# Adaptive-LN attention and MoE kernel: routing side work moved to PSUM banks 4 and 5, and slot-table scatters spread over five periods across the batch-loop edge

A Trainium2 kernel in raw Bass, reviewed for correctness before it was run.

## The reference

~~~python
import numpy as np
import jax
import jax.numpy as jnp
def _softmax(x, axis=-1):
    return jax.nn.softmax(x, axis=axis)
def _gelu(x):
    return jax.nn.gelu(x, approximate=True)
def _silu(x):
    return jax.nn.silu(x)
def _sigmoid(x):
    return jax.nn.sigmoid(x)
def _layernorm(x, axis=-1, eps=1e-05):
    m = jnp.mean(x, axis=axis, keepdims=True)
    v = jnp.var(x, axis=axis, keepdims=True)
    return (x - m) / jnp.sqrt(v + eps)
def _scatter_add(tgt, idx, src, axis=0):
    return tgt.at[idx].add(src)
def _segment_sum(src, seg, n):
    return jax.ops.segment_sum(src, seg, n)
kernel_name = 'mk_adaln_d1_jaxref_r8_e7a46e'
def setup_inputs(seed: int=0):
    np.random.seed(seed)
    _w = jnp.asarray
    def _L0_attn_setup():
        import jax, jax.numpy as jnp
        import numpy as np
        B, T, D_MODEL = (2, 256, 256)
        N_HEADS, D_HEAD = (16, 128)
        MAX_SEQ_LEN = 256
        LOGIT_SOFTCAP = 50.0
        EPS = 1e-06
        def precompute_rope(dim, max_seq_len, theta=10000.0):
            freqs = 1.0 / theta ** (np.arange(0, dim, 2, dtype=np.float32) / dim)
            t = np.arange(max_seq_len, dtype=np.float32)
            angles = np.outer(t, freqs)
            return (jnp.asarray(np.cos(angles)), jnp.asarray(np.sin(angles)))
        def rmsnorm(x, w):
            return x * jax.lax.rsqrt(jnp.mean(x * x, axis=-1, keepdims=True) + EPS) * w
        def apply_rope(x, cos, sin):
            n = x.shape[1]
            x1, x2 = (x[..., ::2], x[..., 1::2])
            c = cos[:n][None, :, None, :]
            s = sin[:n][None, :, None, :]
            out = jnp.stack([x1 * c - x2 * s, x1 * s + x2 * c], axis=-1)
            return out.reshape(x.shape)
        key = jax.random.key(seed)
        ks = jax.random.split(key, 6)
        x = jax.random.normal(ks[0], (B, T, D_MODEL), dtype=jnp.float32)
        wq = 0.02 * jax.random.normal(ks[1], (N_HEADS * D_HEAD, D_MODEL), dtype=jnp.float32)
        wk = 0.02 * jax.random.normal(ks[2], (N_HEADS * D_HEAD, D_MODEL), dtype=jnp.float32)
        wv = 0.02 * jax.random.normal(ks[3], (N_HEADS * D_HEAD, D_MODEL), dtype=jnp.float32)
        wo = 0.02 * jax.random.normal(ks[4], (D_MODEL, N_HEADS * D_HEAD), dtype=jnp.float32)
        q_norm_w = jnp.ones((D_HEAD,), dtype=jnp.float32)
        k_norm_w = jnp.ones((D_HEAD,), dtype=jnp.float32)
        rope_cos, rope_sin = precompute_rope(D_HEAD, MAX_SEQ_LEN)
        return {'x': x, 'wq': wq, 'wk': wk, 'wv': wv, 'wo': wo, 'q_norm_w': q_norm_w, 'k_norm_w': k_norm_w, 'rope_cos': rope_cos, 'rope_sin': rope_sin}
    _L0_attn_in = _L0_attn_setup()
    def _L0_ffn_setup():
        import jax, jax.numpy as jnp
        import numpy as np
        TOP_K = 6
        N_GROUP = 8
        TOPK_GROUP = 3
        CAPACITY = 96
        RSF = 1.0
        key = jax.random.key(seed)
        ks = jax.random.split(key, 8)
        B, S, H = (1, 512, 256)
        E, M = (64, 176)
        MS = 352
        sc = 0.02
        return {'hidden_states': jax.random.normal(ks[0], (B, S, H), jnp.float32), 'gate_weight': jax.random.normal(ks[1], (E, H), jnp.float32) * sc, 'Wg': jax.random.normal(ks[2], (E, M, H), jnp.float32) * sc, 'Wu': jax.random.normal(ks[3], (E, M, H), jnp.float32) * sc, 'Wd': jax.random.normal(ks[4], (E, H, M), jnp.float32) * sc, 'Sg': jax.random.normal(ks[5], (MS, H), jnp.float32) * sc, 'Su': jax.random.normal(ks[6], (MS, H), jnp.float32) * sc, 'Sd': jax.random.normal(ks[7], (H, MS), jnp.float32) * sc}
    _L0_ffn_in = _L0_ffn_setup()
    _L0_c = _w((lambda *s: np.random.randn(*s).astype(np.float32) * 0.05)(4, 256))
    _L0_wmod = _w((lambda *s: np.random.randn(*s).astype(np.float32) * 0.05)(256, 6 * 256) * 256 ** (-0.5))
    _d = {'L0_attn_x': _L0_attn_in['x'], 'L0_attn_wq': _L0_attn_in['wq'], 'L0_attn_wk': _L0_attn_in['wk'], 'L0_attn_wv': _L0_attn_in['wv'], 'L0_attn_wo': _L0_attn_in['wo'], 'L0_attn_q_norm_w': _L0_attn_in['q_norm_w'], 'L0_attn_k_norm_w': _L0_attn_in['k_norm_w'], 'L0_attn_rope_cos': _L0_attn_in['rope_cos'], 'L0_attn_rope_sin': _L0_attn_in['rope_sin'], 'L0_ffn_gate_weight': _L0_ffn_in['gate_weight'], 'L0_ffn_Wg': _L0_ffn_in['Wg'], 'L0_ffn_Wu': _L0_ffn_in['Wu'], 'L0_ffn_Wd': _L0_ffn_in['Wd'], 'L0_ffn_Sg': _L0_ffn_in['Sg'], 'L0_ffn_Su': _L0_ffn_in['Su'], 'L0_ffn_Sd': _L0_ffn_in['Sd'], 'L0_c': _L0_c, 'L0_wmod': _L0_wmod}
    _x0 = _d['L0_attn_x']
    _d['L0_attn_x'] = jax.random.normal(jax.random.fold_in(jax.random.key(seed), 1), (4, 512, 256), dtype=_x0.dtype)
    del _x0
    return _d
def reference(L0_attn_x, L0_attn_wq, L0_attn_wk, L0_attn_wv, L0_attn_wo, L0_attn_q_norm_w, L0_attn_k_norm_w, L0_attn_rope_cos, L0_attn_rope_sin, L0_ffn_gate_weight, L0_ffn_Wg, L0_ffn_Wu, L0_ffn_Wd, L0_ffn_Sg, L0_ffn_Su, L0_ffn_Sd, L0_c, L0_wmod):
    def _L0_attn_ref(x, wq, wk, wv, wo, q_norm_w, k_norm_w, rope_cos, rope_sin):
        import jax, jax.numpy as jnp
        import numpy as np
        B, T, D_MODEL = (2, 256, 256)
        N_HEADS, D_HEAD = (16, 128)
        MAX_SEQ_LEN = 256
        LOGIT_SOFTCAP = 50.0
        EPS = 1e-06
        def precompute_rope(dim, max_seq_len, theta=10000.0):
            freqs = 1.0 / theta ** (np.arange(0, dim, 2, dtype=np.float32) / dim)
            t = np.arange(max_seq_len, dtype=np.float32)
            angles = np.outer(t, freqs)
            return (jnp.asarray(np.cos(angles)), jnp.asarray(np.sin(angles)))
        def rmsnorm(x, w):
            return x * jax.lax.rsqrt(jnp.mean(x * x, axis=-1, keepdims=True) + EPS) * w
        def apply_rope(x, cos, sin):
            n = x.shape[1]
            x1, x2 = (x[..., ::2], x[..., 1::2])
            c = cos[:n][None, :, None, :]
            s = sin[:n][None, :, None, :]
            out = jnp.stack([x1 * c - x2 * s, x1 * s + x2 * c], axis=-1)
            return out.reshape(x.shape)
        Bx, Tx, _ = x.shape
        scale = D_HEAD ** (-0.5)
        q = (x @ wq.T).reshape(Bx, Tx, N_HEADS, D_HEAD).transpose(0, 2, 1, 3)
        k = (x @ wk.T).reshape(Bx, Tx, N_HEADS, D_HEAD).transpose(0, 2, 1, 3)
        v = (x @ wv.T).reshape(Bx, Tx, N_HEADS, D_HEAD).transpose(0, 2, 1, 3)
        q = rmsnorm(q, q_norm_w)
        k = rmsnorm(k, k_norm_w)
        q = apply_rope(q, rope_cos, rope_sin)
        k = apply_rope(k, rope_cos, rope_sin)
        scores = jnp.einsum('bhtd,bhsd->bhts', q, k) * scale
        scores = LOGIT_SOFTCAP * jnp.tanh(scores / LOGIT_SOFTCAP)
        mask = jnp.triu(jnp.ones((Tx, Tx), dtype=bool), k=1)
        scores = jnp.where(mask[None, None], -jnp.inf, scores)
        attn = jax.nn.softmax(scores, axis=-1)
        out = jnp.einsum('bhts,bhsd->bhtd', attn, v)
        out = out.transpose(0, 2, 1, 3).reshape(Bx, Tx, N_HEADS * D_HEAD)
        return out @ wo.T
    def _L0_ffn_ref(hidden_states, gate_weight, Wg, Wu, Wd, Sg, Su, Sd):
        import jax, jax.numpy as jnp
        import numpy as np
        TOP_K = 6
        N_GROUP = 8
        TOPK_GROUP = 3
        CAPACITY = 96
        RSF = 1.0
        B, S, H = hidden_states.shape
        E, M, _ = Wg.shape
        K, NG, TG, C = (TOP_K, N_GROUP, TOPK_GROUP, CAPACITY)
        x = hidden_states.reshape(-1, H)
        T = x.shape[0]
        logits = x.astype(jnp.float32) @ gate_weight.astype(jnp.float32).T
        scores = jax.nn.softmax(logits, axis=-1)
        group_scores = scores.reshape(T, NG, E // NG).max(axis=-1)
        _, gidx = jax.lax.top_k(group_scores, TG)
        gmask = jnp.zeros((T, NG), scores.dtype).at[jnp.arange(T)[:, None], gidx].set(1.0)
        smask = jnp.repeat(gmask, E // NG, axis=1)
        tmp_scores = jnp.where(smask > 0, scores, 0.0)
        topk_w, topk_i = jax.lax.top_k(tmp_scores, K)
        topk_w = topk_w * RSF
        flat = topk_i.reshape(-1)
        oh = jax.nn.one_hot(flat, E, dtype=jnp.int32)
        pos = jnp.sum(jnp.cumsum(oh, axis=0) * oh, axis=-1) - 1
        slot = flat * C + jnp.minimum(pos, C - 1)
        tok = jnp.arange(T * K) // K
        buf = jnp.zeros((E * C, H), x.dtype).at[slot].set(x[tok]).reshape(E, C, H)
        g = jnp.einsum('ech,emh->ecm', buf, Wg)
        u = jnp.einsum('ech,emh->ecm', buf, Wu)
        out = jnp.einsum('ecm,ehm->ech', jax.nn.silu(g) * u, Wd).reshape(E * C, H)
        yk = out[slot].reshape(T, K, H)
        y = jnp.sum(yk * topk_w[..., None].astype(yk.dtype), axis=1)
        shared = jax.nn.silu(x @ Sg.T) * (x @ Su.T) @ Sd.T
        return (y + shared).reshape(B, S, H)
    x = L0_attn_x
    mod = (_silu(L0_c) @ L0_wmod).reshape(L0_c.shape[0], 6, 1, -1)
    sa, ca, ga, sb, cb, gb = (mod[:, 0], mod[:, 1], mod[:, 2], mod[:, 3], mod[:, 4], mod[:, 5])
    ga = (2 * (ga >= 0) - 1) * jnp.maximum(jnp.abs(ga), 0.25)
    gb = (2 * (gb >= 0) - 1) * jnp.maximum(jnp.abs(gb), 0.25)
    h = _layernorm(x, axis=-1) * (1 + ca) + sa
    x = x + ga * _L0_attn_ref(h, L0_attn_wq, L0_attn_wk, L0_attn_wv, L0_attn_wo, L0_attn_q_norm_w, L0_attn_k_norm_w, L0_attn_rope_cos, L0_attn_rope_sin)
    h = _layernorm(x, axis=-1) * (1 + cb) + sb
    x = x + gb * _L0_ffn_ref(h, L0_ffn_gate_weight, L0_ffn_Wg, L0_ffn_Wu, L0_ffn_Wd, L0_ffn_Sg, L0_ffn_Su, L0_ffn_Sd)
    return x
_drawn_inputs = setup_inputs
def setup_inputs(seed=0):
    import zlib
    import numpy as np
    out = dict(_drawn_inputs(seed))
    spreads = {'L0_attn_q_norm_w': (1.0, 0.6), 'L0_attn_k_norm_w': (1.0, 0.6)}
    factors = {'L0_attn_wq': 5.729,
     'L0_attn_wk': 5.74,
     'L0_attn_wv': 4.396,
     'L0_attn_wo': 4.431,
     'L0_attn_rope_cos': 8.0,
     'L0_attn_rope_sin': 8.0,
     'L0_ffn_gate_weight': 8.0,
     'L0_ffn_Wg': 8.0,
     'L0_ffn_Wu': 8.0,
     'L0_ffn_Wd': 8.0,
     'L0_ffn_Sg': 8.0,
     'L0_ffn_Su': 8.0,
     'L0_ffn_Sd': 8.0,
     'L0_c': 4.101,
     'L0_wmod': 4.091}
    for name, (base, spread) in spreads.items():
        noise = np.random.default_rng([zlib.crc32(name.encode()), seed]).standard_normal(out[name].shape)
        drawn = base * np.exp(spread * noise) if base else spread * noise
        out[name] = jnp.asarray(drawn.astype(out[name].dtype))
    for name, factor in factors.items():
        out[name] = (out[name] * factor).astype(out[name].dtype)
    return out
~~~

## The kernel before

This version passed the check below.

Parts that the change does not touch are left out, as marked.

~~~python
from contextlib import ExitStack
import concourse.bass as bass
from concourse import mybir
F32 = mybir.dt.float32
I32 = mybir.dt.int32
U32 = mybir.dt.uint32
F32R = mybir.dt.float32r
ALU = mybir.AluOpType
ACT = mybir.ActivationFunctionType
X = mybir.AxisListType.X
P = 128
B, T, D = 4, 512, 256
TT = T // P
NT = B * TT
NTOK = B * T
KC = D // P
H, DH = 16, 128
CAP = 50.0
E, M = 64, 176
MC = 88
MS = 352
K, NG, GS, TG = 6, 8, 8, 3
C = 96
MSC = [(0, 128), (128, 128), (256, 96)]
OFF = [0, 512, 1024, 896]
PW = 1536
RING = 4
XR = 8
AHEAD = 7
SIDE = 12
STEPS = 45
NACC = 2
SKIP = 8192.0
NOTOK = 4096.0
def build(nc, x, wqkv, wo, qkw, cossin, ct, wmod, gate, sgu, sd, wgu, wd, out):
    with ExitStack() as ctx:
        def sb(name, shape, dt=F32):
            return ctx.enter_context(nc.sbuf_tensor(name, shape, dt))
        def sem(name):
            return ctx.enter_context(nc.semaphore(name))
        ps = ctx.enter_context(nc.psum_tensor("ps", [P, 8, 512], F32))
        h2_d = nc.dram_tensor("h2_rows", (NTOK, D), F32, kind="Internal").ap()
        tab_d = nc.dram_tensor("slot_table", (E * C, 2), F32, kind="Internal").ap()
        h2t_d = nc.dram_tensor("h2_transposed", (B, P, KC * T), F32, kind="Internal").ap()
        acc_d = [nc.dram_tensor(f"acc{a}", (NTOK, D), F32, kind="Internal").ap() for a in range(NACC)]
        o95_d = nc.dram_tensor("last_rows", (E, D), F32, kind="Internal").ap()
        xs = sb("xs", [P, NT, D])
# ... lines 48 to 184 left out
        def head(n):
            return n % H if isinstance(n, int) else n
        def some(count):
            return not (isinstance(count, int) and count <= 0)
        def has_before(b):
            return not (isinstance(b, int) and b == 0)
        def is_last(b):
            return isinstance(b, int) and b == B - 1
        def ln1(b):
            return 0 if isinstance(b, int) and b == 0 else 2 * b - 1
        def ln2(b):
            return 2 * B - 1 if is_last(b) else 2 * b + 2
        def vslot(n):
            return n % 4
        @block.sync
        def _(sp):
            sp.dma_start(cts[:], ct).then_inc(s["ld_c"], 16)
            xr, nf = x.rearrange("(i p) d -> p i d", p=P), 3
            sp.dma_start(xs[:, 0:TT, :], xr[:, 0:TT, :]).then_inc(s["ld_x0"], 16)
            sp.dma_start(wmods, wmod).then_inc(s["ld_wmod"], 16)
            sp.dma_start(wq[:, :, 0:nf, :], wqkv[:, :, 0:nf, :]).then_inc(s["ld_wq0"], 16)
            sp.dma_start(qkws[:], qkw).then_inc(s["ld_small"], 16)
            sp.dma_start(css[:], cossin).then_inc(s["ld_small"], 16)
            sp.dma_start(wq[:, :, nf:H, :], wqkv[:, :, nf:H, :]).then_inc(s["ld_wqkv"], 16)
            sp.dma_start(xs[:, TT:NT, :], xr[:, TT:NT, :]).then_inc(s["ld_x"], 16)
            sp.dma_start(wos[:], wo).then_inc(s["ld_wo"], 16)
            sp.dma_start(gates[:], gate).then_inc(s["ld_gate"], 16)
            for u in range(RING):
                sp.dma_start(wgus[:, u], wgu[u]).then_inc(w_in[u], 16)
                sp.dma_start(wds[:, u], wd[u]).then_inc(w_in[u], 16)
            sp.wait_ge(s["fills"], 2)
            sp.dma_start(tab_d.rearrange("(e s) c -> e (s c)", e=E), fill[:].rearrange("e s c -> e (s c)")).then_inc(s["tables"], 16)
            sp.wait_ge(s["zeros"], 1)
            for a in range(NACC):
                sp.dma_start(acc_d[a].rearrange("(i p) d -> p i d", p=P),
                             zrow[:].unsqueeze(1).to_broadcast([P, NT, D])).then_inc(s["tables"], 16)
            h2_rows = h2_d.rearrange("(b i p) d -> p b i d", b=B, p=P)
            sp.sem_inc(s["tab_free"], 1)
            with sp.Fori(0, B - 1) as b:
                sp.wait_ge(s["hmod"], 2 * b + 2)
                sp.dma_start(h2_rows[:, bass.ds(b, 1)].squeeze(1), xn[:]).then_inc(s["h2_out"], 16)
                sp.wait_ge(s["h2s_rdy"], b + 1)
                sp.dma_start(h2t_d[bass.ds(b, 1)].squeeze(0), h2s.rearrange("p k t -> p (k t)")).then_inc(s["h2t_out"], 16)
                sp.wait_ge(s["tabw"], 16 * TT * K * (b + 1))
                sp.sem_inc(s["tab_free"], 1)
            sp.wait_ge(s["hmod"], 2 * B)
            sp.dma_start(h2_rows[:, B - 1], xn[:]).then_inc(s["h2_out"], 16)
            sp.wait_ge(s["h2s_rdy"], B)
            sp.dma_start(h2t_d[B - 1], h2s.rearrange("p k t -> p (k t)")).then_inc(s["h2t_out"], 16)
            sp.wait_ge(s["logit_ps"], B)
            sp.wait_ge(s["h2t_out"], 16 * B)
            sp.dma_start(h2t.rearrange("p b k t -> p b (k t)"), h2t_d.rearrange("b p n -> p b n")).then_inc(s["ld_sh"], 16)
            sp.dma_start(sgus, sgu).then_inc(s["ld_sh"], 16)
            sp.dma_start(sds[:, 0:2, :], sd[0:2 * P, :].rearrange("(m p) d -> p m d", p=P)).then_inc(s["ld_sh"], 16)
            sp.dma_start(sds[0:MS - 2 * P, 2, :], sd[2 * P:MS, :]).then_inc(s["ld_sh"], 16)
            sp.wait_ge(s["lastp_rdy"], 2)
            sp.wait_ge(s["tables"], 16 * (1 + NACC))
            sp.wait_ge(s["tabw"], 16 * NT * K)
            sp.dma_start(tab_d.rearrange("(e s) c -> e s c", e=E)[:, C - 1, :], lastr).then_inc(s["last_out"], 16)
            sp.wait_ge(s["last_out"], 16)
            sp.dma_start(tabs.rearrange("e s c -> e (s c)"), tab_d.rearrange("(e s) c -> e (s c)", e=E)).then_inc(s["tabl"], 16)
            def gate_up(base, u):
                sp.wait_ge(s["gu_ps"], base + (u + 1))
                sp.dma_start(wgus[:, u], wgu[bass.ds(base + (RING + u), 1)].squeeze(0)).then_inc(w_in[u], 16)
            def last_row(base, u):
                sp.wait_ge(s["orow_rdy"], base + (u + 1))
                sp.dma_start(o95_d[bass.ds(base + u, 1)], orow[C - 1:C, u % RING, :]).then_inc(o95s[u % RING], 16)
            def down_and_row(base, u):
                sp.wait_ge(s["dn_ps"], base + (u + 1))
                sp.dma_start(wds[:, u % RING], wd[bass.ds(base + (RING + u), 1)].squeeze(0)).then_inc(w_in[u % RING], 16)
                last_row(base, u)
            for u in range(RING):
# ... lines 257 to 281 left out
        def _(pool):
# ... lines 283 to 297 left out
            pool.iota(iota8[:], pattern=[[1, NG]], base=0, channel_multiplier=0, allow_small_or_imprecise_dtypes=True).then_inc(s["consts"], 1)
            pool.iota(iotae[:], pattern=[[1, E]], base=0, channel_multiplier=0, allow_small_or_imprecise_dtypes=True).then_inc(s["consts"], 1)
            pool.iota(iota96[:], pattern=[[C, E]], base=0, channel_multiplier=0, allow_small_or_imprecise_dtypes=True).then_inc(s["consts"], 1)
            pool.iota(iotat[:], pattern=[[P, NT]], base=0, channel_multiplier=1, allow_small_or_imprecise_dtypes=True).then_inc(s["consts"], 1)
            pool.iota(iotat1[:], pattern=[[P, NT]], base=1, channel_multiplier=1, allow_small_or_imprecise_dtypes=True).then_inc(s["consts"], 1)
            def ln_rstd(l):
                pool.wait_ge(s["aggr"], TT * (l + 1))
                hold(3)
                pool.tensor_scalar(rstd[:], mv[:, :, 1], 1e-5, None, ALU.add).then_inc(s["var_eps"], 1)
                pool.wait_ge(s["var_eps"], l + 1)
                pool.tensor_tensor(rstd[:], rstd[:], neghalf[:, 0:TT], ALU.pow).then_inc(s["rstd_rdy"], 1)
            def norms(b, n):
                pool.wait_ge(s["ss_rdy"], cnt(b, n))
                hold(2)
                pool.tensor_scalar(rtmp[:], ss[:], 1.0 / DH, 1e-6, ALU.mult, ALU.add).then_inc(s["r_tmp"], 1)
                pool.wait_ge(s["r_tmp"], cnt(b, n))
                pool.tensor_tensor(rn[:, bass.ds(head(n), 1), :].squeeze(1), rtmp[:], neghalf[:], ALU.pow).then_inc(s["r_rdy"], 1)
            def mask(b, n):
                pool.wait_ge(s["expd"], cnt(b, n))
# ... lines 317 to 321 left out
                pool.affine_select(out=d, in_=d, compare_op=ALU.is_ge, fill=0.0, base=0,
                                   pattern=[[1, P]], channel_multiplier=-1).then_inc(s["p_rdy"], 1)
            def table(ks):
                for i, k in ks:
                    pool.indirect_dma_start(tab_d, bass.IndirectOffsetOnAxis(ap=sloti[:, i * K + k:i * K + k + 1], axis=0),
                                            pair[:, i, k, :], None, bounds_check=E * C - 1, oob_is_err=False).then_inc(s["tabw"], 16)
            ik = [(i, k) for i in range(TT) for k in range(K)]
            def period(b, p):
                static = isinstance(p, int)
                mask(b, p)
                if static and p == 1 and has_before(b):
                    ln_rstd(ln2(b - 1))
                if static and p == H - 4 and not is_last(b):
                    ln_rstd(ln1(b + 1))
                if static and 9 <= p < 12 and has_before(b):
                    if p == 9:
                        pool.wait_ge(s["slot_rdy"], b)
                        hold(1)
                    table(ik[8 * (p - 9):8 * (p - 9) + 4])
                if not (is_last(b) and static and p >= H - 2):
                    norms(b, p + 2)
                if static and 9 <= p < 12 and has_before(b):
                    table(ik[8 * (p - 9) + 4:8 * (p - 9) + 8])
            ln_rstd(0)
            norms(0, 0)
            norms(0, 1)
            pool.wait_ge(s["tables"], 16 * (1 + NACC))
            for p in range(2):
                period(0, p)
            with pool.Fori(2, SIDE) as p:
                period(0, p)
            with pool.Fori(0, B - 1) as b:
                for p in range(SIDE, H):
                    period(b, p)
                for p in range(SIDE):
                    period(b + 1, p)
            for p in range(SIDE, H):
                period(B - 1, p)
            ln_rstd(ln2(B - 1))
            pool.wait_ge(s["slot_rdy"], B)
            table(ik)
            def gather(e):
                if e >= XR:
                    pool.wait_ge(s["tr1_ps"], e - XR + 1)
                pool.indirect_dma_start(xg[0:C, e % XR, :], None, h2_d, bass.IndirectOffsetOnAxis(ap=gidx[:, e:e + 1], axis=0),
                                        bounds_check=NTOK - 1, oob_is_err=False).then_inc(xg_in[e % XR], 16)
            pool.wait_ge(s["idx_rdy"], 4)
            pool.wait_ge(s["h2_out"], 16 * B)
            for e in range(AHEAD):
                gather(e)
            for e in range(E):
# ... lines 373 to 377 left out
                pool.indirect_dma_start(acc_d[e % NACC], bass.IndirectOffsetOnAxis(ap=sidx[0:C - 1, e:e + 1], axis=0),
                                        orow[0:C - 1, e % RING, :], None, bounds_check=NTOK - 1, oob_is_err=False,
                                        compute_op=ALU.add).then_inc(ys[e % NACC], 16)
        @block.scalar
        def _(a):
            act_ = nc.scalar.activation
            a.wait_ge(s["ld_c"], 16)
            act_(sc[:], cts[:], ACT.Silu).then_inc(s["silu_c"], 1)
            a.wait_ge(s["silu_c"], 1)
            a.wait_ge(s["modt_ps"], 1)
            act_(modt[:].rearrange("p j b -> p (j b)"), ps[:, 0, 0:4 * B], ACT.Tanh).then_inc(s["modt_sb"], 1)
            a.wait_ge(s["modt_sb"], 1)
            act_(modt[:].rearrange("p j b -> p (j b)"), ps[:, 0, 0:4 * B], ACT.Copy).then_inc(s["modt_sb"], 1)
            def take(b, n):
                a.wait_ge(s["qkv_rdy"], cnt(b, n))
                if some(cnt(b, n - 1)):
                    a.wait_ge(s["ss_rdy"], cnt(b, n - 1))
                act_(sq, ps[:, 0:TT, 0:2 * DH].rearrange("p i (c d) -> p i c d", c=2), ACT.Square).then_inc(s["squared"], 1)
                act_(kr, ps[:, 0:TT, DH:2 * DH], ACT.Copy).then_inc(s["k_copied"], 1)
                dst = vx[:, bass.ds(vslot(n) * TT * (DH + 1), TT * (DH + 1))].rearrange("p (i d) -> p i d", i=TT)[:, :, 0:DH]
                a.wait_ge(s["ones_rdy"], 1)
                act_(dst, ps[:, 0:TT, 2 * DH:3 * DH], ACT.Copy).then_inc(s["v_copied"], 1)
            def weights_high(b, n):
                if some(cnt(b, n - 1)):
                    a.wait_ge(s["qkv_rdy"], cnt(b, n - 1))
                act_(wh[:], wq[:, :, bass.ds(head(n), 1), :].squeeze(2), ACT.Copy).then_inc(s["wh_rdy"], 1)
            def cap(b, n):
                for q, (j, w) in ((1, (0, 512)), (2, (1, 384)), (2, (3, 128)), (3, (2, 256))):
                    a.wait_ge(s["s_rdy"], 3 * cnt(b, n) + (q - 3))
                    act_(prob[:, OFF[j]:OFF[j] + w], sflat[:, OFF[j]:OFF[j] + w], ACT.Tanh,
                         scale=rn[:, bass.ds(head(n), 1), TT + j:TT + j + 1].squeeze(1)).then_inc(s["capped"], 1)
            def exps(b, n):
                a.wait_ge(s["capped"], 4 * cnt(b, n))
                act_(prob[:, 0:1280], prob[:, 0:1280], ACT.Exp, scale=CAP).then_inc(s["expd"], 1)
            def out_t(b, n):
                a.wait_ge(s["ot_ps"], cnt(b, n))
                act_(ot, ps[:, 7, :], ACT.Copy).then_inc(s["ot_rdy"], 1)
            def h2_static(b):
                a.wait_ge(s["xt_ps"], ln2(b) + 1)
                act_(h2s, ps[:, 0:KC, :], ACT.Copy).then_inc(s["h2s_rdy"], 1)
            def logits_out(b):
                a.wait_ge(s["logit_ps"], b + 1)
                act_(lg, ps[:, 0, 0:TT * E].rearrange("p (i e) -> p i e", i=TT), ACT.Copy).then_inc(s["logit_sb"], 1)
            def route_exp(b):
                a.wait_ge(s["soft"], b + 1)
                act_(lg, lg, ACT.Exp).then_inc(s["rt_exp"], 1)
            def period(b, p):
                static = isinstance(p, int)
                cap(b, p)
                if some(cnt(b, p - 1)):
                    out_t(b, p - 1)
                if isinstance(p, int) and p == 3 and has_before(b):
                    h2_static(b - 1)
                exps(b, p)
                if isinstance(p, int) and p == 3 and has_before(b):
                    logits_out(b - 1)
                if not (is_last(b) and isinstance(p, int) and p >= H - 2):
                    take(b, p + 2)
                    if not (is_last(b) and static and p == H - 3):
                        weights_high(b, p + 3)
                if static and p == 8 and has_before(b):
                    a.wait_ge(s["h2t_out"], 16 * b)
                if static and p == 4 and has_before(b):
                    route_exp(b - 1)
            a.wait_ge(s["ld_wq0"], 16)
            weights_high(0, 0)
            take(0, 0)
# ... lines 445 to 463 left out
            with a.Fori(0, B) as b:
                for m, (m0, mw) in enumerate(MSC):
                    a.wait_ge(s["sg_ps"], b * 3 + (m + 1))
                    if m < 2:
                        a.wait_ge(s["sa_rdy"], b * 3 + max(m - 1, 0) if m else b * 3)
                    else:
                        a.wait_ge(s["sa_rdy"], b * 3 + 1)
# ... lines 471 to 507 left out
        def _(v):
# ... lines 509 to 511 left out
            def ln_stats(l, b):
                for i in range(TT):
                    nc.vector.bn_stats(bst[:, i, :], xs[:, bass.ds(b * TT + i, 1), :].squeeze(1)).then_inc(s["stats"], 1)
                v.wait_ge(s["stats"], TT * (l + 1))
                hold(1)
                for i in range(TT):
                    nc.vector.bn_aggr(mv[:, i, :], bst[:, i, :]).then_inc(s["aggr"], 1)
            def ln_norm(l, b):
                v.wait_ge(s["aggr"], TT * (l + 1))
                v.wait_ge(s["rstd_rdy"], l + 1)
                for i in range(TT):
                    ts(xn[:, i, :], xs[:, bass.ds(b * TT + i, 1), :].squeeze(1), mv[:, i, 0:1], rstd[:, i:i + 1],
                       ALU.subtract, ALU.mult).then_inc(s["xn_rdy"], 1)
            def h_modulated(b):
                v.wait_ge(s["xt_ps"], ln1(b) + 1)
                for k in range(KC):
                    ts(full[:, k, :], ps[:, k, :], modt[:, 2 + k, bass.ds(b, 1)], modt[:, k, bass.ds(b, 1)], ALU.mult, ALU.add).then_inc(s["h_full"], 1)
            full = xn[:].rearrange("p i d -> p (i d)").rearrange("p (k t) -> p k t", k=KC)
            def h_split(b):
                v.wait_ge(s["h_full"], KC * (b + 1))
                cp(hth[:], full).then_inc(s["h_high"], 1)
                v.wait_ge(s["h_high"], b + 1)
                tt(htl[:], full, hth[:].bitcast(F32), ALU.subtract).then_inc(s["ht_rdy"], KC)
            def weights_low(b, n):
                v.wait_ge(s["wh_rdy"], cnt(b, n))
                tt(wl[:], wq[:, :, bass.ds(head(n), 1), :].squeeze(2), wh[:].bitcast(F32), ALU.subtract).then_inc(s["wl_rdy"], 1)
            def x_attended(b):
                v.wait_ge(s["y_added"], cnt(b, H - 1))
                tt(yacc, yacc, rows[:, bass.ds(b, 1), 0:1, :].squeeze(1).to_broadcast([P, TT, D]), ALU.mult).then_inc(s["x2_rdy"], 1)
                v.wait_ge(s["x2_rdy"], 2 * b + 1)
                xb = xs[:, bass.ds(b * TT, TT), :]
                tt(xb, xb, yacc, ALU.add).then_inc(s["x2_rdy"], 1)
                v.wait_ge(s["x2_rdy"], 2 * b + 2)
                hold(0)
            def h2_modulated(b):
                v.wait_ge(s["xn_rdy"], TT * (ln2(b) + 1))
                tt(xn[:], xn[:], rows[:, bass.ds(b, 1), 2:3, :].squeeze(1).to_broadcast([P, TT, D]), ALU.mult).then_inc(s["hmod"], 1)
                v.wait_ge(s["hmod"], 2 * b + 1)
                tt(xn[:], xn[:], rows[:, bass.ds(b, 1), 1:2, :].squeeze(1).to_broadcast([P, TT, D]), ALU.add).then_inc(s["hmod"], 1)
            v.wait_ge(s["silu_c"], 1)
            for k in range(KC):
# ... lines 553 to 557 left out
            def squares_sum(b, n):
                v.wait_ge(s["squared"], cnt(b, n))
                if some(cnt(b, n - 1)):
                    v.wait_ge(s["r_rdy"], cnt(b, n - 1))
                nc.vector.tensor_reduce(ss[:].rearrange("p (c i) -> p i c", c=2), sq, X, ALU.add).then_inc(s["ss_rdy"], 1)
            def q_scale(b, n):
                v.wait_ge(s["r_rdy"], cnt(b, n))
# ... lines 565 to 601 left out
            def route_soft(b):
                rt[0] = 0
                v.wait_ge(s["logit_sb"], b + 1)
                step(b, nc.vector.tensor_reduce(mx, lg, X, ALU.max))
                tt(lg, lg, e3(mx, E), ALU.subtract).then_inc(s["soft"], 1)
            def route_groups(b):
                v.wait_ge(s["rt_exp"], b + 1)
# ... lines 609 to 625 left out
                           eif.unsqueeze(2).to_broadcast([P, TT * K, E]), ALU.is_equal))
            def route_counts(b):
                step(b, nc.vector.tensor_reduce(sel, oh.rearrange("p i k e -> p i e k"), X, ALU.add))
                step(b, cp(cum[:, 0, :], cum[:, TT, :]))
                for i in range(TT):
                    ins = tt(cum[:, i + 1, :], cum[:, i, :], sel[:, i, :], ALU.add)
                    if i < TT - 1:
                        step(b, ins)
                ins.then_inc(s["sel_rdy"], 1)
            def route_slots(b):
                v.wait_ge(s["sel_rdy"], b + 1)
                v.wait_ge(s["pos_rdy"], b + 1)
                posv = ps[:, 0, 0:TT * E].rearrange("p (i e) -> p i e", e=E)
                step(b, ts(over, posv, float(C - 1), None, ALU.is_ge))
                tt(cum[:, 0:TT, :], posv, iota96[:].unsqueeze(1).to_broadcast([P, TT, E]), ALU.add).then_inc(s["pos_used"], 1)
                v.wait_ge(s["pos_used"], b + 1)
                step(b, nc.vector.scalar_tensor_tensor(out=cum[:, 0:TT, :], in0=over, scalar=SKIP, in1=cum[:, 0:TT, :], op0=ALU.mult, op1=ALU.add))
                step(b, tt(oh, oh, cum[:, 0:TT, :].unsqueeze(2).to_broadcast([P, TT, K, E]), ALU.mult))
                v.wait_ge(s["tab_free"], b + 1)
                step(b, nc.vector.tensor_reduce(slotf, oh.rearrange("p i k e -> p (i k) e"), X, ALU.add))
            def route_pairs(b):
                step(b, cp(sloti, slotf))
                step(b, cp(pair[:, :, :, 0], iotat[:, bass.ds(b * TT, TT)].unsqueeze(2).to_broadcast([P, TT, K])))
                cp(pair[:, :, :, 1], w8[:, :, 0:K]).then_inc(s["slot_rdy"], 1)
                step(b, tt(over, over, sel, ALU.mult))
                step(b, tt(w95[:, bass.ds(b * TT, TT), :], over, tmp, ALU.mult))
# ... lines 652 to 657 left out
            def clamp_gate(n, c):
                gate_rows = rows[:, :, c, :]
                ts(sign, gate_rows, 0.0, 2.0, ALU.is_ge, ALU.mult).then_inc(s["clamp"], 1)
                nc.vector.scalar_tensor_tensor(out=gate_rows, in0=gate_rows, scalar=-1.0, in1=gate_rows, op0=ALU.mult, op1=ALU.max).then_inc(s["clamp"], 1)
                v.wait_ge(s["clamp"], 4 * n + 2)
                ts(gate_rows, gate_rows, 0.25, None, ALU.max).then_inc(s["clamp"], 1)
                v.wait_ge(s["clamp"], 4 * n + 3)
                nc.vector.scalar_tensor_tensor(out=gate_rows, in0=sign, scalar=-1.0, in1=gate_rows, op0=ALU.add, op1=ALU.mult).then_inc(s["clamp"], 1)
                v.wait_ge(s["clamp"], 4 * n + 4)
            sign = w95[:].rearrange("p i e -> p (i e)").rearrange("p (b d) -> p b d", b=B)
            def period(b, p):
                if not (is_last(b) and isinstance(p, int) and p == H - 1):
                    qk_t(b, p + 1)
                if not has_before(b) and isinstance(p, int) and p < 2:
                    if p == 0:
                        v.wait_ge(s["rows_sb"], B)
                        ts(rows[:, :, 2, :], rows[:, :, 2, :], 1.0, None, ALU.add).then_inc(s["cb_rdy"], 1)
                    clamp_gate(p, (0, 3)[p])
                if isinstance(p, int) and has_before(b):
# ... lines 677 to 707 left out
            v.wait_ge(s["ld_small"], 32)
            tt(css[:].rearrange("p a h -> p (a h)"), css[:].rearrange("p a h -> p (a h)"), css[:].rearrange("p a h -> p (a h)"), ALU.mult).then_inc(s["g_rdy"], 1)
            tt(qkws[:, 0:1], qkws[:, 0:1], qkws[:, 1:2], ALU.mult).then_inc(s["g_rdy"], 1)
            v.wait_ge(s["g_rdy"], 2)
            tt(g[:], css[:, 0, :], css[:, 1, :], ALU.add).then_inc(s["g_rdy"], 1)
            v.wait_ge(s["g_rdy"], 3)
            ts(g[:], g[:], qkws[:, 0:1], DH ** -0.5 / CAP, ALU.mult, ALU.mult).then_inc(s["g_rdy"], 1)
            v.wait_ge(s["modt_sb"], 2)
            ts(modt[:, 2:4, :], modt[:, 2:4, :], 1.0, None, ALU.add).then_inc(s["modt_sb"], 1)
            v.wait_ge(s["g_rdy"], 4)
            v.wait_ge(s["modt_sb"], 3)
# ... lines 719 to 729 left out
            q_scale(0, 1)
            weights_low(0, 2)
            rows_out(2)
            rows_out(3)
            v.wait_ge(s["consts"], 11)
            v.wait_ge(s["ld_x"], 16)
            for p in range(2):
                period(0, p)
            with v.Fori(2, SIDE) as p:
                period(0, p)
            nc.vector.memset(cum[:, TT, :], 0.0).then_inc(s["carry"], 1)
            nc.vector.memset(lastp, 0.0).then_inc(s["carry"], 1)
            v.wait_ge(s["carry"], 2)
            v.wait_ge(s["cb_rdy"], 1)
            with v.Fori(0, B - 1) as b:
                for p in range(SIDE, H):
                    period(b, p)
                for p in range(SIDE):
                    period(b + 1, p)
            for p in range(SIDE, H):
                period(B - 1, p)
            y_add(B - 1, H - 1)
            x_attended(B - 1)
            ln_stats(ln2(B - 1), B - 1)
            ln_norm(ln2(B - 1), B - 1)
# ... lines 755 to 757 left out
            v.wait_ge(s["lastt_ps"], 1)
            nc.vector.tensor_reduce(lastr[:, 0:1], ps[0:E, 6, 0:P], X, ALU.max).then_inc(s["last_in"], 1)
            v.wait_ge(s["last_in"], 1)
            ts(lastr[:, 0:1], lastr[:, 0:1], -1.0, 0.0, ALU.add, ALU.max).then_inc(s["lastp_rdy"], 1)
            nc.vector.memset(lastr[:, 1:2], 1.0).then_inc(s["lastp_rdy"], 1)
            for q in range(4):
                v.wait_ge(s["w95_ps"], q + 1)
                cp(w95t[:, q * T:(q + 1) * T], ps[0:E, 6 + q % 2, :]).then_inc(s["w95_sb"], 1)
            with v.Fori(0, B) as b:
                for m, (m0, mw) in enumerate(MSC):
                    v.wait_ge(s["sg_act"], b * 3 + (m + 1))
                    if m == 0:
                        v.wait_ge(s["sdn_ps"], 2 * b)
                    tt(acts[0:mw, m, :], ps[0:mw, 2 * (m % 2) + 1, :], sg[0:mw, m % 2, :], ALU.mult).then_inc(s["sa_rdy"], 1)
                for q in range(2):
                    v.wait_ge(s["sdn_ps"], 2 * b + (q + 1))
                    cp(shr[:, 2 * q:2 * q + 2, :], ps[:, 4 + q, :].rearrange("p (i d) -> p i d", i=2)).then_inc(s["shr_rdy"], 1)
                v.wait_ge(s["shr_rdy"], 2 * b + 2)
                tt(shr, shr, rows[:, bass.ds(b, 1), 3:4, :].squeeze(1).to_broadcast([P, TT, D]), ALU.mult).then_inc(s["x_shared"], 1)
                v.wait_ge(s["x_shared"], 2 * b + 1)
                xb = xs[:, bass.ds(b * TT, TT), :]
                tt(xb, xb, shr, ALU.add).then_inc(s["x_shared"], 1)
            v.wait_ge(s["tabt"], 1)
            cp(idf, ps[0:C, 6, 0:E]).then_inc(s["tabt_sb"], 1)
# ... lines 782 to 806 left out
            for b in range(B):
                sl = slice(b * TT, (b + 1) * TT)
                v.wait_ge(acc_in[b], 16 * NACC)
                tt(accs[0][:, sl], accs[0][:, sl], accs[1][:, sl], ALU.add).then_inc(s["cmb2"], 1)
                v.wait_ge(s["cmb2"], 3 * b + 1)
                v.wait_ge(s["cmb_ps"], b + 1)
                tt(accs[0][:, sl], ps[:, 2 * b:2 * b + 2, :].rearrange("p a (u d) -> p (a u) d", d=D), accs[0][:, sl], ALU.add).then_inc(s["cmb2"], 1)
                v.wait_ge(s["cmb2"], 3 * b + 2)
                tt(accs[0][:, sl], accs[0][:, sl], rows[:, b, 3:4, :].to_broadcast([P, TT, D]), ALU.mult).then_inc(s["cmb2"], 1)
                v.wait_ge(s["cmb2"], 3 * b + 3)
                tt(xs[:, sl], xs[:, sl], accs[0][:, sl], ALU.add).then_inc(s["cmb"], 1)
        @block.tensor
        def _(pe):
            mm = pe.matmul
            pe.wait_ge(s["ld_wmod"], 16)
            pe.wait_ge(s["silu_c"], 1)
            for j in range(4):
                for k in range(KC):
                    last = mm(ps[:, 0, j * B:(j + 1) * B], wmods[:, k, j * P:(j + 1) * P], sc[:, k, :], start=(k == 0), stop=(k == KC - 1))
            last.then_inc(s["modt_ps"], 1)
            def mod_rows(b):
                for h in range(2):
                    for k in range(KC):
                        last = mm(ps[:, 4 + 2 * (b % 2) + h, :], scb[:, k, b, :], wmods[:, k, 2 * D + h * T:2 * D + (h + 1) * T],
                                  start=(k == 0), stop=(k == KC - 1))
                last.then_inc(s["rows_ps"], 1)
            def xn_t():
                for k in range(KC):
                    for i in range(TT):
                        last = pe.transpose(ps[:, k, i * P:(i + 1) * P], xn[:, i, k * P:(k + 1) * P], ident[:])
                last.then_inc(s["xt_ps"], 1)
            def qkv(b, n):
                before = cnt(b, n - 1)
                if some(before):
                    pe.wait_ge(s["v_copied"], before)
                    pe.wait_ge(s["q_scaled"], before)
                if isinstance(n, int) and n % H == 0:
                    pe.wait_ge(s["ht_rdy"], KC * (b + n // H + 1))
                pe.wait_ge(s["wl_rdy"], cnt(b, n))
                for i in range(TT):
                    if i == 2 and some(before):
                        pe.wait_ge(s["qt_rdy"], before)
# ... lines 849 to 875 left out
            def o_t(b, n):
# ... lines 877 to 879 left out
                last.then_inc(s["ot_ps"], 1)
            def proj(b, n):
                pe.wait_ge(s["ot_rdy"], cnt(b, n))
                for i in range(TT):
# ... lines 884 to 887 left out
                if some(cnt(b, n - 1)):
                    pe.wait_ge(s["ot_rdy"], cnt(b, n - 1))
                for i in range(TT):
                    o = ps[:, 7, i * (DH + 1):(i + 1) * (DH + 1)] if i < 3 else ps[:, 6, 256:257 + DH]
                    for j in range(i + 1):
                        c = OFF[j] + (i - j) * P
                        last = mm(o, prob[:, c:c + P], vx[:, bass.ds((vslot(n) * TT + j) * (DH + 1), DH + 1)],
                                  start=(j == 0), stop=(j == i))
                last.then_inc(s["o_rdy"], 1)
            pe.wait_ge(s["consts"], 4)
            def h1_t(b):
                pe.wait_ge(s["xn_rdy"], TT * (ln1(b) + 1))
                xn_t()
            def h2_t(b):
                pe.wait_ge(s["hmod"], 2 * b + 2)
                xn_t()
            def router(b):
                pe.wait_ge(s["h2s_rdy"], b + 1)
                for i in range(TT):
                    for k in range(KC):
                        last = mm(ps[:, 0, i * E:(i + 1) * E], h2s[:, k, i * P:(i + 1) * P], gates[:, k, :], start=(k == 0), stop=(k == KC - 1))
                last.then_inc(s["logit_ps"], 1)
            def positions(b):
                pe.wait_ge(s["sel_rdy"], b + 1)
                mm(ps[:, 0, 0:TT * E], tri[:], sel.rearrange("p i e -> p (i e)"), start=True, stop=False)
                mm(ps[:, 0, 0:TT * E], ones[:], cum[:, 0:TT, :].rearrange("p i e -> p (i e)"), start=False, stop=True).then_inc(s["pos_rdy"], 1)
            def period(b, p):
                static = isinstance(p, int)
                scores(b, p)
                if some(cnt(b, p - 1)):
                    o_t(b, p - 1)
                if not (is_last(b) and static and p == H - 1):
                    qk_t(b, p + 1)
                side = True
                if static and p == 3 and has_before(b):
                    h2_t(b - 1)
                elif static and p == 8 and has_before(b):
                    positions(b - 1)
                elif static and p == H - 3 and not is_last(b):
                    h1_t(b + 1)
                else:
                    side = False
                if side:
                    pe.wait_ge(s["capped"], 4 * cnt(b, p))
                    proj(b, p - 1)
                    if p == 3:
                        router(b - 1)
                if not (is_last(b) and static and p >= H - 2):
                    if static and p == 3 and has_before(b):
                        pe.wait_ge(s["logit_sb"], b)
                    if static and p == 8 and has_before(b):
                        pe.wait_ge(s["pos_used"], b)
                    if static and p == H - 3 and not is_last(b):
                        pe.wait_ge(s["h_full"], KC * (b + 2))
                    qkv(b, p + 2)
                if not side and some(cnt(b, p - 1)):
                    pe.wait_ge(s["capped"], 4 * cnt(b, p))
                    proj(b, p - 1)
                pv(b, p)
            h1_t(0)
            qkv(0, 0)
            pe.wait_ge(s["scb_rdy"], KC)
            mod_rows(0)
            mod_rows(1)
            qk_t(0, 0)
            qkv(0, 1)
            pe.wait_ge(s["rows_sb"], 2)
            mod_rows(2)
# ... lines 956 to 974 left out
            router(B - 1)
            pe.wait_ge(s["logit_sb"], B)
            positions(B - 1)
            pe.wait_ge(s["lastp_upd"], B)
            pe.transpose(ps[0:E, 6, 0:P], lastp, ident[:]).then_inc(s["lastt_ps"], 1)
            pe.wait_ge(s["lastp_rdy"], 2)
            for q in range(4):
# ... lines 982 to 1062 left out
def kernel(**inputs):
# ... lines 1064 to 1090 left out
    for name, v in arrays.items():
        feed[f"in_{name}"] = c(v)
        args.append(nc.dram_tensor(f"in_{name}", v.shape, F32, kind="ExternalInput").ap())
    args.append(nc.dram_tensor("out_0", (NTOK, D), F32, kind="ExternalOutput").ap())
# ... lines 1095 to 1098 left out
~~~

## The change

The per-batch side work (h and h2 transposes, router logits, expert positions) moves from banks 0 and 1, which the QKV projection needs, to banks 4 and 5, which are free between the tanh cap and the output projection. QKV then no longer waits for that work, and the router runs one period later than the h2 transpose. The 24 indirect slot-table writes per batch are spread over periods 9 to 13 so that Pool is not held up in three of them. Since periods 12 and 13 sit at the head of the rolled batch loop, the first trip issues nine blank writes with out-of-range slots, and the `tabw` counts are raised by `BLANK`.

~~~diff
--- before.py
+++ after.py
@@ -31,8 +31,11 @@
 STEPS = 45
 NACC = 2
 SKIP = 8192.0
 NOTOK = 4096.0
+SPREAD = {9: (0, 3), 10: (3, 6), 11: (9, 6), 12: (15, 6), 13: (21, 3)}
+BLANK = 9
+NOSLOT = 16384
 def build(nc, x, wqkv, wo, qkw, cossin, ct, wmod, gate, sgu, sd, wgu, wd, out):
     with ExitStack() as ctx:
         def sb(name, shape, dt=F32):
             return ctx.enter_context(nc.sbuf_tensor(name, shape, dt))
@@ -195,8 +198,9 @@
         def ln2(b):
             return 2 * B - 1 if is_last(b) else 2 * b + 2
         def vslot(n):
             return n % 4
+        SB = 4
         @block.sync
         def _(sp):
             sp.dma_start(cts[:], ct).then_inc(s["ld_c"], 16)
             xr, nf = x.rearrange("(i p) d -> p i d", p=P), 3
@@ -224,9 +228,9 @@
                 sp.wait_ge(s["hmod"], 2 * b + 2)
                 sp.dma_start(h2_rows[:, bass.ds(b, 1)].squeeze(1), xn[:]).then_inc(s["h2_out"], 16)
                 sp.wait_ge(s["h2s_rdy"], b + 1)
                 sp.dma_start(h2t_d[bass.ds(b, 1)].squeeze(0), h2s.rearrange("p k t -> p (k t)")).then_inc(s["h2t_out"], 16)
-                sp.wait_ge(s["tabw"], 16 * TT * K * (b + 1))
+                sp.wait_ge(s["tabw"], 16 * (TT * K * (b + 1) + BLANK))
                 sp.sem_inc(s["tab_free"], 1)
             sp.wait_ge(s["hmod"], 2 * B)
             sp.dma_start(h2_rows[:, B - 1], xn[:]).then_inc(s["h2_out"], 16)
             sp.wait_ge(s["h2s_rdy"], B)
@@ -238,9 +242,9 @@
             sp.dma_start(sds[:, 0:2, :], sd[0:2 * P, :].rearrange("(m p) d -> p m d", p=P)).then_inc(s["ld_sh"], 16)
             sp.dma_start(sds[0:MS - 2 * P, 2, :], sd[2 * P:MS, :]).then_inc(s["ld_sh"], 16)
             sp.wait_ge(s["lastp_rdy"], 2)
             sp.wait_ge(s["tables"], 16 * (1 + NACC))
-            sp.wait_ge(s["tabw"], 16 * NT * K)
+            sp.wait_ge(s["tabw"], 16 * (NT * K + BLANK))
             sp.dma_start(tab_d.rearrange("(e s) c -> e s c", e=E)[:, C - 1, :], lastr).then_inc(s["last_out"], 16)
             sp.wait_ge(s["last_out"], 16)
             sp.dma_start(tabs.rearrange("e s c -> e (s c)"), tab_d.rearrange("(e s) c -> e (s c)", e=E)).then_inc(s["tabl"], 16)
             def gate_up(base, u):
@@ -332,25 +336,28 @@
                 if static and p == 1 and has_before(b):
                     ln_rstd(ln2(b - 1))
                 if static and p == H - 4 and not is_last(b):
                     ln_rstd(ln1(b + 1))
-                if static and 9 <= p < 12 and has_before(b):
+                first, many = SPREAD[p] if static and p in SPREAD and has_before(b) else (0, 0)
+                if many == 6:
+                    table(ik[first:first + 3])
+                    first += 3
+                if not (is_last(b) and static and p >= H - 2):
+                    norms(b, p + 2)
+                if many:
                     if p == 9:
                         pool.wait_ge(s["slot_rdy"], b)
                         hold(1)
-                    table(ik[8 * (p - 9):8 * (p - 9) + 4])
-                if not (is_last(b) and static and p >= H - 2):
-                    norms(b, p + 2)
-                if static and 9 <= p < 12 and has_before(b):
-                    table(ik[8 * (p - 9) + 4:8 * (p - 9) + 8])
+                    table(ik[first:first + 3])
             ln_rstd(0)
             norms(0, 0)
             norms(0, 1)
             pool.wait_ge(s["tables"], 16 * (1 + NACC))
             for p in range(2):
                 period(0, p)
             with pool.Fori(2, SIDE) as p:
                 period(0, p)
+            pool.wait_ge(s["carry"], 4)
             with pool.Fori(0, B - 1) as b:
                 for p in range(SIDE, H):
                     period(b, p)
                 for p in range(SIDE):
@@ -413,24 +420,24 @@
                 a.wait_ge(s["ot_ps"], cnt(b, n))
                 act_(ot, ps[:, 7, :], ACT.Copy).then_inc(s["ot_rdy"], 1)
             def h2_static(b):
                 a.wait_ge(s["xt_ps"], ln2(b) + 1)
-                act_(h2s, ps[:, 0:KC, :], ACT.Copy).then_inc(s["h2s_rdy"], 1)
+                act_(h2s, ps[:, SB:SB + KC, :], ACT.Copy).then_inc(s["h2s_rdy"], 1)
             def logits_out(b):
                 a.wait_ge(s["logit_ps"], b + 1)
-                act_(lg, ps[:, 0, 0:TT * E].rearrange("p (i e) -> p i e", i=TT), ACT.Copy).then_inc(s["logit_sb"], 1)
+                act_(lg, ps[:, SB, 0:TT * E].rearrange("p (i e) -> p i e", i=TT), ACT.Copy).then_inc(s["logit_sb"], 1)
             def route_exp(b):
                 a.wait_ge(s["soft"], b + 1)
                 act_(lg, lg, ACT.Exp).then_inc(s["rt_exp"], 1)
             def period(b, p):
                 static = isinstance(p, int)
                 cap(b, p)
                 if some(cnt(b, p - 1)):
                     out_t(b, p - 1)
+                exps(b, p)
                 if isinstance(p, int) and p == 3 and has_before(b):
                     h2_static(b - 1)
-                exps(b, p)
-                if isinstance(p, int) and p == 3 and has_before(b):
+                if isinstance(p, int) and p == 4 and has_before(b):
                     logits_out(b - 1)
                 if not (is_last(b) and isinstance(p, int) and p >= H - 2):
                     take(b, p + 2)
                     if not (is_last(b) and static and p == H - 3):
@@ -524,9 +531,9 @@
                        ALU.subtract, ALU.mult).then_inc(s["xn_rdy"], 1)
             def h_modulated(b):
                 v.wait_ge(s["xt_ps"], ln1(b) + 1)
                 for k in range(KC):
-                    ts(full[:, k, :], ps[:, k, :], modt[:, 2 + k, bass.ds(b, 1)], modt[:, k, bass.ds(b, 1)], ALU.mult, ALU.add).then_inc(s["h_full"], 1)
+                    ts(full[:, k, :], ps[:, (SB if has_before(b) else 0) + k, :], modt[:, 2 + k, bass.ds(b, 1)], modt[:, k, bass.ds(b, 1)], ALU.mult, ALU.add).then_inc(s["h_full"], 1)
             full = xn[:].rearrange("p i d -> p (i d)").rearrange("p (k t) -> p k t", k=KC)
             def h_split(b):
                 v.wait_ge(s["h_full"], KC * (b + 1))
                 cp(hth[:], full).then_inc(s["h_high"], 1)
@@ -634,9 +641,9 @@
                 ins.then_inc(s["sel_rdy"], 1)
             def route_slots(b):
                 v.wait_ge(s["sel_rdy"], b + 1)
                 v.wait_ge(s["pos_rdy"], b + 1)
-                posv = ps[:, 0, 0:TT * E].rearrange("p (i e) -> p i e", e=E)
+                posv = ps[:, SB, 0:TT * E].rearrange("p (i e) -> p i e", e=E)
                 step(b, ts(over, posv, float(C - 1), None, ALU.is_ge))
                 tt(cum[:, 0:TT, :], posv, iota96[:].unsqueeze(1).to_broadcast([P, TT, E]), ALU.add).then_inc(s["pos_used"], 1)
                 v.wait_ge(s["pos_used"], b + 1)
                 step(b, nc.vector.scalar_tensor_tensor(out=cum[:, 0:TT, :], in0=over, scalar=SKIP, in1=cum[:, 0:TT, :], op0=ALU.mult, op1=ALU.add))
@@ -738,9 +745,11 @@
             with v.Fori(2, SIDE) as p:
                 period(0, p)
             nc.vector.memset(cum[:, TT, :], 0.0).then_inc(s["carry"], 1)
             nc.vector.memset(lastp, 0.0).then_inc(s["carry"], 1)
-            v.wait_ge(s["carry"], 2)
+            nc.vector.memset(sloti, NOSLOT).then_inc(s["carry"], 1)
+            nc.vector.memset(pair, 0.0).then_inc(s["carry"], 1)
+            v.wait_ge(s["carry"], 4)
             v.wait_ge(s["cb_rdy"], 1)
             with v.Fori(0, B - 1) as b:
                 for p in range(SIDE, H):
                     period(b, p)
@@ -829,12 +838,12 @@
                     for k in range(KC):
                         last = mm(ps[:, 4 + 2 * (b % 2) + h, :], scb[:, k, b, :], wmods[:, k, 2 * D + h * T:2 * D + (h + 1) * T],
                                   start=(k == 0), stop=(k == KC - 1))
                 last.then_inc(s["rows_ps"], 1)
-            def xn_t():
+            def xn_t(bank):
                 for k in range(KC):
                     for i in range(TT):
-                        last = pe.transpose(ps[:, k, i * P:(i + 1) * P], xn[:, i, k * P:(k + 1) * P], ident[:])
+                        last = pe.transpose(ps[:, bank + k, i * P:(i + 1) * P], xn[:, i, k * P:(k + 1) * P], ident[:])
                 last.then_inc(s["xt_ps"], 1)
             def qkv(b, n):
                 before = cnt(b, n - 1)
                 if some(before):
@@ -896,52 +905,50 @@
                 last.then_inc(s["o_rdy"], 1)
             pe.wait_ge(s["consts"], 4)
             def h1_t(b):
                 pe.wait_ge(s["xn_rdy"], TT * (ln1(b) + 1))
-                xn_t()
+                xn_t(SB if has_before(b) else 0)
             def h2_t(b):
                 pe.wait_ge(s["hmod"], 2 * b + 2)
-                xn_t()
+                xn_t(SB)
             def router(b):
                 pe.wait_ge(s["h2s_rdy"], b + 1)
                 for i in range(TT):
                     for k in range(KC):
-                        last = mm(ps[:, 0, i * E:(i + 1) * E], h2s[:, k, i * P:(i + 1) * P], gates[:, k, :], start=(k == 0), stop=(k == KC - 1))
+                        last = mm(ps[:, SB, i * E:(i + 1) * E], h2s[:, k, i * P:(i + 1) * P], gates[:, k, :], start=(k == 0), stop=(k == KC - 1))
                 last.then_inc(s["logit_ps"], 1)
             def positions(b):
                 pe.wait_ge(s["sel_rdy"], b + 1)
-                mm(ps[:, 0, 0:TT * E], tri[:], sel.rearrange("p i e -> p (i e)"), start=True, stop=False)
-                mm(ps[:, 0, 0:TT * E], ones[:], cum[:, 0:TT, :].rearrange("p i e -> p (i e)"), start=False, stop=True).then_inc(s["pos_rdy"], 1)
+                mm(ps[:, SB, 0:TT * E], tri[:], sel.rearrange("p i e -> p (i e)"), start=True, stop=False)
+                mm(ps[:, SB, 0:TT * E], ones[:], cum[:, 0:TT, :].rearrange("p i e -> p (i e)"), start=False, stop=True).then_inc(s["pos_rdy"], 1)
             def period(b, p):
                 static = isinstance(p, int)
                 scores(b, p)
                 if some(cnt(b, p - 1)):
                     o_t(b, p - 1)
                 if not (is_last(b) and static and p == H - 1):
                     qk_t(b, p + 1)
-                side = True
+                if static and p in (3, 4, 8) and has_before(b) or static and p == H - 3 and not is_last(b):
+                    pe.wait_ge(s["capped"], 4 * cnt(b, p))
+                    if p == 3:
+                        h2_t(b - 1)
+                    elif p == 4:
+                        router(b - 1)
+                    elif p == 8:
+                        positions(b - 1)
+                    else:
+                        h1_t(b + 1)
+                if not (is_last(b) and static and p >= H - 2):
+                    qkv(b, p + 2)
                 if static and p == 3 and has_before(b):
-                    h2_t(b - 1)
-                elif static and p == 8 and has_before(b):
-                    positions(b - 1)
-                elif static and p == H - 3 and not is_last(b):
-                    h1_t(b + 1)
-                else:
-                    side = False
-                if side:
-                    pe.wait_ge(s["capped"], 4 * cnt(b, p))
-                    proj(b, p - 1)
-                    if p == 3:
-                        router(b - 1)
-                if not (is_last(b) and static and p >= H - 2):
-                    if static and p == 3 and has_before(b):
-                        pe.wait_ge(s["logit_sb"], b)
-                    if static and p == 8 and has_before(b):
-                        pe.wait_ge(s["pos_used"], b)
-                    if static and p == H - 3 and not is_last(b):
-                        pe.wait_ge(s["h_full"], KC * (b + 2))
-                    qkv(b, p + 2)
-                if not side and some(cnt(b, p - 1)):
+                    pe.wait_ge(s["h2s_rdy"], b)
+                if static and p == 4 and has_before(b):
+                    pe.wait_ge(s["logit_sb"], b)
+                if static and p == 8 and has_before(b):
+                    pe.wait_ge(s["pos_used"], b)
+                if static and p == H - 3 and not is_last(b):
+                    pe.wait_ge(s["h_full"], KC * (b + 2))
+                if some(cnt(b, p - 1)):
                     pe.wait_ge(s["capped"], 4 * cnt(b, p))
                     proj(b, p - 1)
                 pv(b, p)
             h1_t(0)
~~~

## The check

The check is the build for the chip, then a run in the instruction-level simulator with its race detector on. The run must end, and the outputs must be finite and agree with the reference within bounds. The ways it can end:

A. it passes
B. a data race: two accesses to the same memory (SBUF, PSUM or DRAM) that nothing orders, a PSUM bank conflict among them
C. a semaphore race: a wait that different increments can meet, or an increment or clear that is not ordered with a wait and can change what the wait sees
D. deadlock or hang: instructions wait on each other for ever, whether the build finds the cycle, the simulator stops, or the run times out
E. NaN or inf turns up in an output or on the way
F. wrong values: finite, but they differ from the reference by more than the check allows
G. a read of memory that was never written or still holds another tile's data, or an access out of bounds
H. the build refuses the kernel: no space, an operand or instruction that the hardware rules do not allow, or a check of the builder such as low-precision accumulation
I. the chip stops the program with an error

## The review, before the run

**Slot-table buffers `sloti` and `pair` (riskiest).**
- Inside `pool.Fori(0, B - 1)`, `b` is a register, so `has_before(b)` is true even on trip 0. Periods 12 and 13 then issue 6 + 3 = 9 scatters. They read `sloti` columns 15 to 23 and the matching `pair` entries.
- Their start is ordered. Vector memsets both buffers, and Pool waits with `pool.wait_ge(s["carry"], 4)`, which needs all four memsets. 16384 exceeds `E * C - 1` = 6143, so nothing lands in `tab_d`.
- Their end is the problem. In trip 0, at a later period of batch 1, Vector runs `route_slots(0)` and `route_pairs(0)`. These overwrite the buffers with `cp(sloti, slotf)` and the two `pair` copies.
- The only visible guard is `v.wait_ge(s["tab_free"], b + 1)`, a wait for 1. That 1 comes from `sp.sem_inc(s["tab_free"], 1)` ahead of SP's loop, with no `tabw` wait before it.
- The first `tabw` wait is for 16·(24 + 9) = 528. It comes after batch 0's real scatters, which themselves wait for `slot_rdy`, so after the overwrite.
- No visible wait therefore observes completion of the blank DMAs before Vector rewrites their sources. Later Pool instructions show only that the DMAs were issued. The Trainium skill's DMA page says the completion semaphore is the ordering an author has.
- In practice several periods separate the two. The blanks also write nothing, so values would stay right, but a happens-before check should object. A `tabw` wait for 16·9 before the first `tab_free` increment would close it.

**Counts.**
- `SPREAD` covers 3 + 6 + 6 + 6 + 3 = 24, with slices 0..24 and no gap.
- Pool's total is 9 + 4·24 = 105, matching `NT * K + BLANK` = 96 + 9.
- From batch 1 on, `tab_free` ≥ j + 1 needs `tabw` ≥ 16·(24j + 9). That is reached in period (j, 13), before Vector's next overwrite in batch j + 1. Safe, and no cycle.

**PSUM banks 4 and 5.**
- Scores go there first. Side work waits for `capped` at 4·cnt(b, p), so ACT has read all the scores.
- Period 3: the transpose is read by `h2_static`, and `proj` waits for `h2s_rdy`.
- Period 4: router, then `logit_sb`, then `proj`.
- Period 8: positions, then `pos_used`, then `proj`.
- Period 13: `h1_t`, then `h_full` at KC·(b + 2), then `proj`. All four are ordered.
- QKV uses banks 0 to 3, so dropping its waits is sound.
- `h1_t` and `h_modulated` use the same bank rule: 0 for literal batch 0, otherwise 4.
- Epilogue: `hmod` follows the last y add, `logit_sb` separates router from positions, and `lastp_upd` should keep later bank-4 writers behind `posv`'s readers.

**Deadlock.**
- `proj(b, 7)` now waits for `pos_used`, and `proj(b, 12)` for `h_full`. Both come from Vector.
- If Vector adds those projections before its side work in the same period, this is a cycle. The visible side block starts directly after `qk_t`, which favours the safe order, but the body is not shown.
- Logits now appear in period 4. `route_soft` must not precede that period's requirements on Vector. ACT's `route_exp` at the end of period 4 fits that.

**Lifetimes.** `h2s` already had to survive until the `h2t_out` wait at period 8, so reading it in period 4 is inside its lifetime. `lg` is only written later than before.

**Initialisation, dtypes and numerics.** `sloti` and `pair` are fully written before the blanks. An integer memset gives 16384, and even its float bits would be out of range. The arithmetic is unchanged.

**Least trust:** the unchanged first `tab_free` increment against the nine new blank DMAs.

A 21%, B 60%, C 3%, D 11%, E 0.5%, F 1.5%, G 1%, H 1.5%, I 0.5%.

Forecast: B.

## The result

The version failed with a data race.

~~~text
RaceCondition: Single-core race (core 0)
WRITE(arena2) without proper synchronization with prior op READ(arena2) that updates tabw to 16, but this WRITE only waited on tabw >= 0.
Prior Instruction I-386 :  PL DMACopy out=[dt.float32@slot_table_set:[[2, 6144], [1, 2]]] in=[dt.float32@arena2_set+8494:[[8704, 128], [1, 2]], dt.int32@arena2_set+8063:[[8704, 128], [1, 1]], R[Pool_val_6143_384]] queue=qPoolDynamic mode=Copy oob_is_err=False cce_op=AluOpType.bypass single_packet=False ant_dge_precooked=False  update:S[tabw]+=16
Current Instruction I-3107 : DVE TensorCopy out=[dt.int32@arena2_set+8048:[[8704, 128], [1, 24]]] in=[dt.float32@arena2_set+8024:[[8704, 128], [1, 24]]]  update:S[rt]++1
~~~

## The repair

A later version passed the same check. Against the failing version:

~~~diff
--- before.py
+++ after.py
@@ -217,18 +217,19 @@
                 sp.dma_start(wgus[:, u], wgu[u]).then_inc(w_in[u], 16)
                 sp.dma_start(wds[:, u], wd[u]).then_inc(w_in[u], 16)
             sp.wait_ge(s["fills"], 2)
             sp.dma_start(tab_d.rearrange("(e s) c -> e (s c)", e=E), fill[:].rearrange("e s c -> e (s c)")).then_inc(s["tables"], 16)
             sp.wait_ge(s["zeros"], 1)
             for a in range(NACC):
                 sp.dma_start(acc_d[a].rearrange("(i p) d -> p i d", p=P),
                              zrow[:].unsqueeze(1).to_broadcast([P, NT, D])).then_inc(s["tables"], 16)
             h2_rows = h2_d.rearrange("(b i p) d -> p b i d", b=B, p=P)
+            sp.wait_ge(s["tabw"], 16 * BLANK)
             sp.sem_inc(s["tab_free"], 1)
             with sp.Fori(0, B - 1) as b:
                 sp.wait_ge(s["hmod"], 2 * b + 2)
                 sp.dma_start(h2_rows[:, bass.ds(b, 1)].squeeze(1), xn[:]).then_inc(s["h2_out"], 16)
                 sp.wait_ge(s["h2s_rdy"], b + 1)
                 sp.dma_start(h2t_d[bass.ds(b, 1)].squeeze(0), h2s.rearrange("p k t -> p (k t)")).then_inc(s["h2t_out"], 16)
                 sp.wait_ge(s["tabw"], 16 * (TT * K * (b + 1) + BLANK))
                 sp.sem_inc(s["tab_free"], 1)
             sp.wait_ge(s["hmod"], 2 * B)
~~~

## Why

**The fault.** The change makes Pool issue scatters from `sloti` and `pair` before batch 0 has been routed. Vector's first overwrite of those buffers is not ordered behind them.

In `with pool.Fori(0, B - 1) as b:` the batch index is a register, so `has_before(b)` is true on trip 0. Periods 12 and 13 are literal integers found in `SPREAD`. Trip 0 therefore issues 6 + 3 = 9 blank scatters, reading columns 15 to 23 of `sloti`.

**How the message arises.**
1. Vector memsets `sloti` and `pair`, and Pool passes `pool.wait_ge(s["carry"], 4)`. The start of the blanks is ordered.
2. Pool reaches period 12 of trip 0. Its first table entry is index 15, from `12: (15, 6)`.
3. The tool's prior instruction reads int32 offsets at `arena2_set+8063`. The later write starts at `arena2_set+8048` and covers 24 columns. 8063 − 8048 = 15, and "updates tabw to 16" marks the first `tabw` increment of the run. This is the first blank.
4. For batch 0, Vector waits with `v.wait_ge(s["tab_free"], b + 1)`, a wait for 1. It then runs `step(b, cp(sloti, slotf))`, the reported int32 TensorCopy of 24 columns that updates `rt`.
5. That 1 comes from `sp.sem_inc(s["tab_free"], 1)` ahead of SP's loop. No `tabw` wait stands before it, hence "only waited on tabw >= 0".

Before the change, the opening increment was sound, because no scatter had been issued when batch 0's slots were written.

The in-loop wait was raised to `16 * (TT * K * (b + 1) + BLANK)`, first 16·(24 + 9) = 528. It counts the blanks correctly, but too late for batch 0. It needs batch 0's real scatters, which wait for `slot_rdy`, which follows the overwrite. For j ≥ 1 the overwrite waits for 16·(24j + 9), exactly the scatters issued by then, so only batch 0 is exposed.

**The repair.** One line does it: `sp.wait_ge(s["tabw"], 16 * BLANK)` before the first `tab_free` increment. 16·9 = 144 is all that `tabw` can reach at that point. The next scatters need `slot_rdy`, which needs this `tab_free`, so only the nine full completions can meet the wait. Vector's wait for `tab_free` then implies that the blanks have finished reading.

This cures the fault, since the added edge is real completion order. It brings no cycle. The blanks need only earlier work. SP's next step, `sp.wait_ge(s["hmod"], 2 * b + 2)`, waits for a later period anyway.

**Not involved.** The repair leaves the move to `SB = 4`, the new places of `router` and `proj`, the four memsets, `NOSLOT` and the two raised `tabw` counts as they were. The repaired version passes with all of them.

**Not settled.** The tool names one pair of accesses. The same missing edge should cover the other eight blanks, and the two copies into `pair` against the blanks' data reads. No report of those is shown. The call that runs batch 0's `route_pairs` is in left-out lines; the message's `tabw >= 0` is what ties the write to batch 0.

## On a chip

The code leaves the hazard open on a chip: a blank delayed past the overwrite could take new offsets, no longer be out of range, and scatter zeroed or half-updated `pair` rows into `tab_d`. Several periods separate the two, so harm looks unlikely, and nothing shown ran on a chip. This rests on the code and on the Trainium skill's "DMA: Bandwidth & Descriptors" page, which says that data movement is known to be finished only when the full completion increment has arrived.

## The review in hindsight

The forecast was right, and the line named as least trusted is the place that the repair changes. The deciding step was to ask about the end of the blanks' reads as well as their start. The review followed `tab_free` = 1 back to "`sp.sem_inc(s["tab_free"], 1)` ahead of SP's loop, with no `tabw` wait before it", and then showed that the first `tabw` wait, 528, lies after the overwrite. Its proposed wait for 16·9 is the shown repair.

One real flaw is the sentence "The blanks also write nothing, so values would stay right". That is assured only while the blanks read the old `NOSLOT` offsets. If the race really fired, they could read new offsets and write rows. The argument used the outcome of the safe order to judge the unsafe one. The distance of several periods, which the review also gave, is the better reason to expect right values.

The deadlock doubt about `proj` waiting for `pos_used` and `h_full` turned on Vector lines that are left out. The repaired version passes with those waits unchanged.

## What to carry to other kernels

When a rolled loop makes the first trip issue dummy DMAs, count them in every guard on their source buffers, above all in the opening credit that lets the first real write through without a wait. A semaphore primed before a loop with no wait in front of it is right only if nothing issued against the buffer can still be in flight when the first write runs. A blank transfer still reads its offsets and names its source as an input, so the next writer of either must be ordered behind its completion.
